# A change to a kernel

A Trainium2 kernel in raw Bass. Each change is traced through the code before it is run; then its result is given, and at the end why.

## The inputs

From the reference program:

~~~python
kernel_name = 'mk_perceiver_d1_seqx_r4_2d76fa'
~~~

The reference program's inputs, by name, type and shape:

~~~text
x: float32 [64, 32, 256]
ctx_1024: float32 [64, 257, 256]
L0_xattn_w_q: float32 [256, 1024]
L0_xattn_w_k: float32 [256, 1024]
L0_xattn_w_v: float32 [256, 1024]
L0_xattn_w_o: float32 [1024, 256]
L0_attn_Wq: float32 [256, 256]
L0_attn_Wk: float32 [256, 256]
L0_attn_Wv: float32 [256, 256]
L0_attn_Wo: float32 [256, 256]
L0_attn_bo: float32 [256]
L0_ffn_w_gate: float32 [704, 256]
L0_ffn_w_up: float32 [704, 256]
L0_ffn_w_down: float32 [256, 704]
~~~

## The kernel

This version passes the check below. Parts that the changes do not touch are left out, as marked.

~~~python
from contextlib import ExitStack
import concourse.bass as bass
from concourse import mybir
P = 128
ALU = mybir.AluOpType
ACT = mybir.ActivationFunctionType
F32 = mybir.dt.float32
U32 = mybir.dt.uint32
BF16 = mybir.dt.bfloat16
AX_X = mybir.AxisListType.X
LN_EPS = 1e-5
MASK_ADD = -10000.0
# ... lines 13 to 20 left out
class Chain:
    def __init__(self, eng, sem, per_tile):
        self.eng, self.sem, self.per_tile = eng, sem, per_tile
    def begin(self, tile):
        self.base, self.n = tile * self.per_tile, 0
    def __call__(self, ins):
        self.n += 1
        assert self.n <= self.per_tile
        ins.then_inc(self.sem, 1)
        self.eng.wait_ge(self.sem, self.base + self.n)
    def later(self, ins):
        self.n += 1
        ins.then_inc(self.sem, 1)
    def sync(self):
        self.eng.wait_ge(self.sem, self.base + self.n)
    def end(self):
        assert self.n == self.per_tile, (self.n, self.per_tile)
def perceiver_layer(nc, x, ctx_1024, xw_q, xw_k, xw_v, xw_o, sw_q, sw_k, sw_v, sw_o, sb_o,
                    w_gate, w_up, w_down, out):
    B, SQ, D = x.shape
    SK = ctx_1024.shape[1]
    XI = xw_q.shape[1]
    F = w_gate.shape[0]
    H = 16
    XD, SD = XI // H, D // H
    N = B * SQ
    T = N // P
    BT = P // SQ
    KD = D // P
    XP = XI // P
    FC = -(-F // P)
    FR = F - (FC - 1) * P
    NB, FB = D // QBLK, F // QBLK
    HG = P // SQ
# ... lines 55 to 70 stand in the diff
        ident = sb("ident", [P, P])
        xwq = sb("xwq", [P, KD, XI])
        xwk = sb("xwk", [P, KD, XI])
        xwv = sb("xwv", [P, KD, XI])
        xwo = sb("xwo", [P, XP, D])
        swq, swk, swv, swo = (sb(n, [P, KD, D]) for n in ("swq", "swk", "swv", "swo"))
        bo_rows = sb("bo_rows", [P, D])
        wgT = sb("wgT", [P, KD, F])
        wuT = sb("wuT", [P, KD, F])
        wdT = sb("wdT", [P, FC, D])
        neg_half = sb("neg_half", [P, T])
        key_mask = sb("key_mask", [P, SK])
# ... lines 83 to 88 stand in the diff
        NS = T - 1 - W0
        WB = -(-NBLK // NS)
        WS = WB * QBLK
        w_raw = sb("w_raw", [P, NS * WS])
        w_cur, w_pow, w_xn = sb("w_cur", [P, WS]), sb("w_pow", [P, WS]), sb("w_xn", [P, WS])
        w_amax, w_scale, w_inv = sb("w_amax", [P, WB]), sb("w_scale", [P, WB]), sb("w_inv", [P, WB])
        s_dw, s_wq = sem("weight_steps"), sem("weight_slice_quantised")
        needs_all_keys = sb("needs_all_keys", [P, 1], mybir.dt.int32)
# ... lines 97 to 99 left out
        a_v = sb("a_v", [P, H, SD + 1])
# ... lines 101 to 108 left out
        SLAB = BT * SK * D // P
        wt_bank = (bank[2], bank[3], bank45[:, 0, :], bank45[:, 1, :], bank67[:, 1, :])
# ... lines 111 to 117 left out
        for c0 in range(0, FC, 2):
            for rows, cs in ((P, [c for c in (c0, c0 + 1) if F - c * P >= P]),
                             (FR, [c for c in (c0, c0 + 1) if F - c * P < P])):
                if cs:
                    groups.append(([(w_down_at + k * F + c * P, rows, P, (i * KD + k) * P)
                                    for i, c in enumerate(cs) for k in range(KD)], rows, len(cs) * D,
                                   wdT[0:rows, cs[0]:cs[-1] + 1, :].rearrange("p c d -> p (c d)")))
        def statistics(part, step):
# ... lines 126 to 129 left out
            nc.vector.tensor_scalar(n_ve[:, t0:t1], n_mv[:, t0:t1, 1], LN_EPS, None, ALU.add).then_inc(s_n_ve, 1)
# ... lines 131 to 151 left out
        def cross_attention():
            with ExitStack() as st1:
                def psb(name, shape, dt=F32):
                    return st1.enter_context(nc.sbuf_tensor("x_" + name, shape, dt))
                NAT = 3
                c_first = psb("keys_in_rows", [P, NAT, D])
                crows = psb("first_keys", [P, KD, T - NAT, BT, SQ])
                call = psb("first_keysT", [P, KD, T - NAT, BT, SQ])
# ... lines 160 to 164 left out
                kb = psb("k_blocks", [P, XP, BT, 2, SQ])
                v = psb("v", [P, XI])
                pr = psb("probs", [P, H, SQ])
                pm, psum_, pinv = psb("pmax", [P, H]), psb("psum", [P, H]), psb("pinv", [P, H])
                pT = psb("probsT", [P, H, SQ])
                oT = psb("oT", [P, XP, BT, SQ])
# ... lines 171 to 182 left out
                s_const, s_const_ready = sem("const_steps"), sem("const_ready")
# ... lines 184 to 196 left out
                s_s, s_sh, s_e, s_p = sem("scores"), sem("shifted"), sem("exp_ready"), sem("probsT_ready")
# ... lines 198 to 206 left out
                ctx_heads = ctx_1024.rearrange("(t f) s d -> f s t d", f=BT)
                ctx_blocks = ctx_1024.rearrange("(t f) s d -> s t f d", f=BT)
                KB = KD * P // 32
                ctx_slabs = ctx_1024.rearrange("b s d -> (b s d)").rearrange("(t p n) -> p t n", t=T, p=P)
                def sp_program(sp):
# ... lines 212 to 214 left out
                    def load_key_rows(part):
                        t0, t1 = NPARTS[part]
                        for f in range(BT):
# ... lines 218 to 262 left out
                def pool_program(pool):
                    def masks():
# ... lines 265 to 267 left out
                        for g in range(HG):
                            rows = slice(g * SQ, (g + 1) * SQ)
                            step(nc.gpsimd.affine_select(out=key_mask[rows, :], in_=key_mask[rows, :],
# ... lines 271 to 275 left out
                    def blanks():
                        if w_down_at + KD * F < w_raw.shape[1]:
                            nc.gpsimd.memset(w_raw[:, w_down_at + KD * F:], 0.0)
                        step(nc.gpsimd.memset(head_rows[:], 1.0))
# ... lines 280 to 285 left out
                        nc.gpsimd.memset(a_v[:], 1.0).then_inc(s_clear, 1)
                        nc.gpsimd.memset(f_hqT[:], 0.0).then_inc(s_clear, 1)
                        nc.gpsimd.memset(key_copies[:], 0.0)
                        step(nc.gpsimd.memset(causal_rows[:], 0.0))
                        step(nc.gpsimd.affine_select(out=causal_rows[0:SQ], in_=causal_rows[0:SQ],
                                                     compare_op=ALU.is_ge, fill=NEG_HUGE, base=0,
                                                     pattern=[[0, BT], [1, SQ]], channel_multiplier=-1))
                        step(nc.gpsimd.affine_select(out=key_copies[:], in_=key_copies[:],
                                                     compare_op=ALU.not_equal, fill=1.0, base=0,
                                                     pattern=[[0, H], [1, SQ]], channel_multiplier=-1))
                        step(nc.gpsimd.affine_select(out=head_rows[:], in_=head_rows[:], compare_op=ALU.is_ge,
# ... lines 297 to 303 stand in the diff
                                            base=0, pattern=[[-1, P]], channel_multiplier=1)
                    step(nc.gpsimd.memset(neg_half[:], -0.5))
                    for part, (t0, t1) in enumerate(PARTS):
                        pool.wait_ge(s_ve, part + 1)
                        nc.gpsimd.tensor_tensor(rstd[:, t0:t1], ve[:, t0:t1], neg_half[:, t0:t1],
                                                ALU.pow).then_inc(s_rstd, 1)
                        if part == 0:
                            masks()
                            blanks()
# ... lines 313 to 315 left out
                def pe_program(pe):
                    def turn(t):
# ... lines 318 to 321 left out
                        if isinstance(t, int) and t < NAT:
                            pe.wait_ge(s_c0[0 if t == 0 else 1], 16 * BT)
# ... lines 324 to 327 left out
                    def project_q(t):
                        if not (isinstance(t, int) and t == 0):
                            pe.wait_ge(s_x1, t)
                        for j in range(XP):
                            for k in range(KD):
                                last = nc.tensor.matmul(bank67[:, j // 4, (j % 4) * P:(j % 4 + 1) * P],
# ... lines 334 to 344 left out
                    def scores(t):
# ... lines 346 to 348 left out
                        for j in range(XP):
                            for b in range(BT):
                                last = nc.tensor.matmul(bank[0][b * SQ:(b + 1) * SQ, j * 2 * SQ:(j + 1) * 2 * SQ],
                                                        qT[:, j, b * SQ:(b + 1) * SQ],
                                                        kb[:, j, b].rearrange("p h k -> p (h k)"),
                                                        start=True, stop=True, tile_position=(0, b * SQ))
                        last.then_inc(s_s, 1)
                    def project_v(t, last_o):
                        if last_o is not None:
                            pe.wait_ge(s_oc, last_o)
                        for half in range(2):
                            for k in range(KD):
                                last = nc.tensor.matmul(bank45[:, half, :], xcT[:, KD + k, :],
# ... lines 362 to 364 left out
                    def weigh(t, spread):
                        pe.wait_ge(s_p, t + 1)
                        pe.wait_ge(s_vc, t + 1)
                        if spread is not None:
                            pe.wait_ge(s_kc, spread + 1)
                            pe.wait_ge(s_kca, spread + 1)
                        for h in range(H):
                            j, half = h // 2, (h % 2) * XD
                            for b in range(BT):
                                rows = slice(b * SQ, (b + 1) * SQ)
                                last = nc.tensor.matmul(bank2345[half:half + XD, b, j * SQ:(j + 1) * SQ],
                                                        v[rows, h * XD:(h + 1) * XD], pT[rows, h, :],
                                                        start=True, stop=True, tile_position=(b * SQ, half))
                        last.then_inc(s_o, 1)
                    def output(t):
                        pe.wait_ge(s_oc, t + 1)
                        for j in range(XP):
                            last = nc.tensor.matmul(bank67[:, 0, 0:D], oT[:, j].rearrange("p b q -> p (b q)"),
# ... lines 383 to 425 left out
                    for n, (parts, rows, width, dst) in enumerate(groups):
# ... lines 427 to 438 left out
                def act_program(act):
# ... lines 440 to 447 left out
                    def copy_q(t):
                        act.wait_ge(s_q, t + 1)
                        act.wait_ge(s_qu, t + 1)
                        nc.scalar.copy(qT[:].rearrange("p (a j) n -> p a (j n)", a=2), bank67[:]).then_inc(s_qc, 1)
# ... lines 452 to 454 left out
                    def copy_v(t):
                        act.wait_ge(s_v, t + 1)
                        nc.scalar.copy(v[:].rearrange("p (a n) -> p a n", a=2), bank45[:]).then_inc(s_vc, 1)
                    def copy_o(t):
                        act.wait_ge(s_o, t + 1)
                        nc.scalar.copy(oT[:].rearrange("p j b q -> p b j q"),
                                       bank2345[:, :, 0:XP * SQ].rearrange("p b (j q) -> p b j q", q=SQ))\
# ... lines 462 to 467 left out
                    def spread_k(t):
                        act.wait_ge(s_k, t + 1)
                        for i in range(2):
                            rows = slice(i * XD, (i + 1) * XD)
                            last = nc.scalar.copy(kb[rows, 4:8, :, i, :].rearrange("p j b k -> p (j b) k"),
                                                  bank[3][rows, :].rearrange("p (n k) -> p n k", k=SQ))
# ... lines 474 to 487 left out
                    for part, (t0, t1) in enumerate(KPARTS):
# ... lines 489 to 503 left out
                    for n, (parts, rows, width, dst) in enumerate(groups):
                        act.wait_ge(s_wt, n + 1)
                        nc.scalar.copy(dst, wt_bank[n % len(wt_bank)][0:rows, 0:width]).then_inc(s_wtc, 1)
                def dve_program(dve):
# ... lines 508 to 512 left out
                    def spread_k(t):
                        dve.wait_ge(s_k, t + 1)
                        for i in range(2):
                            rows = slice(i * XD, (i + 1) * XD)
                            last = nc.vector.tensor_copy(kb[rows, 0:4, :, i, :].rearrange("p j b k -> p (j b) k"),
                                                         bank[2][rows, :].rearrange("p (n k) -> p n k", k=SQ))
                        last.then_inc(s_kc, 1)
                    def softmax_shift(t):
                        dve.wait_ge(s_s, t + 1)
                        step(nc.vector.scalar_tensor_tensor(
                            out=pr[:], in0=bank[0][:].rearrange("p (h k) -> p h k", h=H), scalar=XD ** -0.5,
                            in1=key_mask[:, 0:SQ].unsqueeze(1).to_broadcast([P, H, SQ]),
                            op0=ALU.mult, op1=ALU.add))
                        step(nc.vector.tensor_reduce(pm[:], pr[:], AX_X, ALU.max))
                        nc.vector.tensor_tensor(pr[:], pr[:], pm[:].unsqueeze(2).to_broadcast([P, H, SQ]),
                                                ALU.subtract).then_inc(s_sh, 1)
                    def watch_queries(t):
                        dve.wait_ge(s_qc, t + 1)
                        nc.vector.tensor_reduce(q_red[:], qT[:], AX_X, ALU.max,
# ... lines 532 to 534 left out
                    def watch_context(t):
                        dve.wait_ge(s_sl, 16 * t + 16)
                        slab_step.begin(t)
                        nc.vector.tensor_reduce(c_red[:], slab[:], AX_X, ALU.max,
# ... lines 539 to 542 left out
                    def softmax_divide(t):
                        dve.wait_ge(s_e, t + 1)
                        step(nc.vector.tensor_reduce(psum_[:], pr[:], AX_X, ALU.add))
                        step(nc.vector.reciprocal(pinv[:], psum_[:]))
                        step(nc.vector.tensor_tensor(pr[:], pr[:], pinv[:].unsqueeze(2).to_broadcast([P, H, SQ]),
# ... lines 548 to 550 left out
                    def add_residual(t):
                        dve.wait_ge(s_y, t + 1)
                        nc.vector.tensor_tensor(tile_of(xall, t), bank67[:, 0, 0:D], tile_of(xall, t),
                                                ALU.add).then_inc(s_x1, 1)
# ... lines 555 to 565 left out
                    def row_statistics(part):
# ... lines 567 to 574 left out
                        start(nc.vector.tensor_scalar(ve[:, t0:t1], mv[:, t0:t1, 1], LN_EPS, None, ALU.add))
                        dve.sem_inc(s_ve, 1)
                    def tile_step(t, residual, context, rows, spread, slice_):
# ... lines 578 to 586 left out
                        if rows:
# ... lines 588 to 596 left out
                    start = Chain(dve, s_ln, 3 * len(PARTS))
                    step = Chain(dve, s_d, 2 + 1 + 3)
                    slab_step = Chain(dve, s_dc, 1)
                    w_step = Chain(dve, s_dw, 9)
# ... lines 601 to 612 left out
                    nc.vector.tensor_tensor(wk_abs[:, 0, :], wk_abs[:, 0, :], wk_abs[:, 1, :], ALU.add)\
# ... lines 614 to 643 left out
                    fin = Chain(dve, s_fin, 5)
# ... lines 645 to 649 left out
                    n_step = Chain(dve, s_n, 2)
# ... lines 651 to 655 left out
                    fin(nc.vector.tensor_reduce(tops[0:XP, 1:2], bank[0][0:XP, 0:2], AX_X, ALU.max))
# ... lines 657 to 662 left out
                    fin(nc.vector.tensor_reduce(tops_all[:], bank[1][0:1, 0:2 * P].rearrange("p (i n) -> p i n", n=P),
                                                AX_X, ALU.max))
# ... lines 665 to 673 left out
        def all_keys():
            with ExitStack() as st1:
                def psb(name, shape, dt=F32):
                    return st1.enter_context(nc.sbuf_tensor("g_" + name, shape, dt))
# ... lines 678 to 694 left out
                qz = psb("q_padded", [P, H, SQ])
# ... lines 696 to 698 left out
                neg_max = psb("neg_max", [P, H // HG])
                esum = psb("exp_sum", [P, H // HG])
                einv = psb("exp_inv", [P, H // HG])
# ... lines 702 to 724 left out
                G = H // HG
# ... lines 726 to 728 left out
                keys = bank45
# ... lines 730 to 754 left out
                def pe_program(pe):
                    with failed(pe):
# ... lines 757 to 766 left out
                        with pe.Fori(0, B) as b:
# ... lines 768 to 783 left out
                            for n in range(NKV):
                                if n >= 2:
                                    pe.wait_ge(s_kvc, b * NKV + n)
                                for k in range(KD):
                                    if n < XP:
                                        last = nc.tensor.matmul(bank45[:, n % 2, 0:SK], xwk[:, k, n * P:(n + 1) * P],
                                                                ctxT[:, k, :], start=(k == 0), stop=(k == KD - 1))
                                    else:
                                        c, half = divmod(n - XP, 2)
                                        m = crows(c)
                                        last = nc.tensor.matmul(bank45[0:m, n % 2, 0:VH],
# ... lines 795 to 800 left out
                            def scores(g):
                                for r in range(HG):
                                    h = g * HG + r
                                    last = nc.tensor.matmul(bank[1 + g % 2][r * SQ:(r + 1) * SQ, 0:SK], qz[:, h, :],
                                                            kT[:, h // 2, :], start=True, stop=True,
                                                            tile_position=(0, r * SQ))
                                last.then_inc(s_s, 1)
                            scores(0)
                            for g in range(G):
# ... lines 810 to 818 left out
                                for r in range(HG):
                                    h = g * HG + r
                                    half = (h % 2) * XD
                                    for c in range(KC):
                                        m = crows(c)
                                        last = nc.tensor.matmul(
                                            bank67[half:half + XD, 0, (h // 2) * SQ:(h // 2 + 1) * SQ],
                                            v[0:m, c, h * XD:(h + 1) * XD], pT[0:m, g % 2, c, r * SQ:(r + 1) * SQ],
                                            start=(c == 0), stop=(c == KC - 1), tile_position=(0, half))
# ... lines 828 to 830 left out
                            for j in range(XP):
                                last = nc.tensor.matmul(bank67[0:SQ, 1, 0:D], oT[:, j, :], xwo[:, j, :],
                                                        start=(j == 0), stop=(j == XP - 1))
                            last.then_inc(s_y, 1)
                def act_program(act):
                    with failed(act):
# ... lines 837 to 843 left out
                        with act.Fori(0, B) as b:
                            act.wait_ge(s_ct, b + 2)
                            nc.scalar.copy(ctxT[:], keys[:, :, 0:SK]).then_inc(s_cc, 1)
                            for n in range(NKV):
                                act.wait_ge(s_kv, b * NKV + n + 1)
                                if n < XP:
                                    nc.scalar.copy(kT[:, n, :], bank45[:, n % 2, 0:SK]).then_inc(s_kvc, 1)
                                else:
                                    c, half = divmod(n - XP, 2)
                                    m = crows(c)
                                    nc.scalar.copy(v[0:m, c, half * VH:(half + 1) * VH],
                                                   bank45[0:m, n % 2, 0:VH]).then_inc(s_kvc, 1)
                            for g in range(G):
                                act.wait_ge(s_m, b * G + g + 1)
                                nc.scalar.activation(sc[:, g % 2, :], sc[:, g % 2, :], ACT.Exp,
                                                     bias=neg_max[:, g:g + 1], scale=1.0,
# ... lines 860 to 866 left out
                            nc.scalar.copy(oT[:], bank67[:, 0, 0:XP * SQ].rearrange("p (j q) -> p j q", j=XP))\
# ... lines 868 to 870 left out
                            nc.scalar.copy(y[:], bank67[0:SQ, 1, 0:D]).then_inc(s_yc, 1)
                        act.wait_ge(s_n_shift, 3)
                def dve_program(dve):
                    with failed(dve):
                        dve.wait_ge(s_xl, 16)
                        step = Chain(dve, s_ln, T)
# ... lines 877 to 883 left out
                        nc.vector.tensor_scalar(ve[:], mv[:, :, 1], LN_EPS, None, ALU.add).then_inc(s_ve, 1)
# ... lines 885 to 893 left out
                        step = Chain(dve, s_gd, 3 * G)
                        with dve.Fori(0, B) as b:
                            step.begin(b)
                            dve.wait_ge(s_q, b + 1)
                            for half in range(2):
                                rows = slice(half * XD, (half + 1) * XD)
                                nc.vector.tensor_copy(
                                    qz[rows, :, :].rearrange("p (j o) q -> p o j q", o=2)[:, half],
                                    bank[0][rows, 0:XP * SQ].rearrange("p (j q) -> p j q", j=XP)).then_inc(s_qc, 1)
                            for g in range(G):
                                dve.wait_ge(s_s, b * G + g + 1)
                                step(nc.vector.scalar_tensor_tensor(out=sc[:, g % 2, :], in0=bank[1 + g % 2][:, 0:SK],
                                                                    scalar=XD ** -0.5, in1=key_mask[:],
                                                                    op0=ALU.mult, op1=ALU.add))
                                nc.vector.tensor_reduce(neg_max[:, g:g + 1], sc[:, g % 2, :], AX_X, ALU.max,
# ... lines 909 to 916 left out
                        nc.vector.tensor_tensor(xall[:].rearrange("p t d -> p (t d)"),
                                                xall[:].rearrange("p t d -> p (t d)"),
                                                xnT[:].rearrange("p k n -> p (k n)"), ALU.add).then_inc(s_x1, 1)
# ... lines 920 to 924 left out
                        n_step = Chain(dve, s_n, 1)
                        n_step.begin(2)
                        statistics(2, n_step)
                        shifts(dve, 2)
                return sp_program, pool_program, pe_program, act_program, dve_program
        def rest():
            with ExitStack() as st2:
                def psb(name, shape, dt=F32):
                    return st2.enter_context(nc.sbuf_tensor(name, shape, dt))
# ... lines 934 to 940 stand in the diff
                a_inv = psb("a_inv", [P, H])
                a_o = psb("a_o", [P, D])
                a_oT = psb("a_oT", [P, KD, P])
                a_res = psb("a_res", [P, D])
                f_stats, f_mv, f_ve, f_rstd = psb("f_stats", [P, 6]), psb("f_mv", [P, 2]), psb("f_ve", [P, 1]), \
                    psb("f_rstd", [P, 1])
                f_xn = psb("f_xn", [P, D])
                f_grid_x = psb("f_grid_x", [P, D])
# ... lines 949 to 958 left out
                s_a = sem("a_dve_steps")
                s_fx, s_f = sem("x_dve_steps"), sem("f_dve_steps")
                s_n_xn = sem("n_xn_ready")
                s_n_xt, s_n_xc = sem("n_xn_turned"), sem("n_xnT_ready")
                s_a_qk, s_a_qc, s_a_kb = sem("a_qk_projected"), sem("a_qT_ready"), sem("a_kblocks_ready")
                s_a_v, s_a_vc = sem("a_v_projected"), sem("a_v_ready")
                s_a_s, s_a_sh, s_a_e = sem("a_scores"), sem("a_shifted"), sem("a_exp_ready")
# ... lines 966 to 975 left out
                s_f_g, s_f_u, s_f_th, s_f_h = sem("f_gate"), sem("f_up"), sem("f_tanh_ready"), sem("f_hidden_ready")
                s_f_hq, s_f_ht, s_f_hc = sem("f_hq_ready"), sem("f_hq_turned"), sem("f_hqT_ready")
                s_f_d, s_f_out, s_stored = sem("f_down"), sem("f_out_ready"), sem("out_stored")
                A_STEPS, X_STEPS, F_STEPS = 2, 1 + 2 + 1 + 3 + 2, 2 + 3 + 2
                def steps(eng, step):
                    for t in range(-1, 3):
                        step(t, True, t >= 0, t >= 1, t >= 2, False)
                    with eng.Fori(3, T - 1) as t:
# ... lines 984 to 989 stand in the diff
                    sp.sem_inc(s_stored, 16)
                    with sp.Fori(0, T) as t:
                        sp.wait_ge(s_f_out, t + 2)
                        sp.dma_start(out_dram[:, bass.ds(t, 1), :].rearrange("p o d -> p (o d)"),
                                     f_out[:]).then_inc(s_stored, 16)
                    sp.wait_ge(s_stored, 16 * T + 16)
                def pool_program(pool):
                    def root(ve, rstd, ready, done, t):
                        pool.wait_ge(ready, t + 1)
                        nc.gpsimd.tensor_tensor(rstd[:], ve[:], neg_half[:, 0:1], ALU.pow).then_inc(done, 1)
                    def rescale_x(t):
# ... lines 1001 to 1003 left out
                        nc.gpsimd.tensor_tensor(f_xq[:].rearrange("p (n e) -> p n e", e=QBLK),
                                                f_xn[:].rearrange("p (n e) -> p n e", e=QBLK),
                                                f_scale_x[:].unsqueeze(2).to_broadcast([P, NB, QBLK]),
                                                ALU.mult).then_inc(s_f_xq, 1)
                    def residual(t):
                        pool.wait_ge(s_x2, t + 1)
                        nc.gpsimd.tensor_tensor(a_res[:], xall[:, bass.ds(t, 1), :].rearrange("p o d -> p (o d)"),
                                                bo_rows[:], ALU.add).then_inc(s_a_res, 1)
                    def step(t, project, attend, norm, gate, down):
                        if norm:
                            root(f_ve, f_rstd, s_f_ve, s_f_rstd, t - 1)
                        if attend:
                            residual(t)
                        if norm:
                            rescale_x(t - 1)
                    pool.wait_ge(s_load, 16 * 5)
# ... lines 1020 to 1035 stand in the diff
                            pe.wait_ge(s_a_sh, shifted)
                        if turned is not None:
                            pe.wait_ge(s_n_xc, turned)
                        pe.wait_ge(s_f_hq, t + 1)
                        for c in range(FC):
                            m = P if c < FC - 1 else FR
                            last = nc.tensor.transpose(h_bank[c // 4][0:m, (c % 4) * P:(c % 4 + 1) * P],
                                                       f_hq[:, c * P:c * P + m], ident[:])
                        last.then_inc(s_f_ht, 1)
# ... lines 1045 to 1050 left out
                    def down_product(t, gated):
                        pe.wait_ge(s_f_hc, t + 1)
                        pe.wait_ge(s_f_out, t + 1)
                        if gated is not None:
# ... lines 1055 to 1059 left out
                    def turn_xq(t, projected):
# ... lines 1061 to 1065 left out
                        for k in range(KD):
                            last = nc.tensor.transpose(bank67[:, 1, k * P:(k + 1) * P], f_xq[:, k * P:(k + 1) * P],
                                                       ident[:])
                        last.then_inc(s_f_xt, 1)
                    def gate_up(t, added):
# ... lines 1071 to 1073 left out
                        if added is not None:
                            pe.wait_ge(s_f_out, added)
                        for w, dst, done in ((wgT, bank45, s_f_g), (wuT, bank67, s_f_u)):
                            for k in range(KD):
                                for c0, c1 in ((0, 512), (512, F)):
                                    last = nc.tensor.matmul(dst[:, c0 // 512, 0:c1 - c0], f_xqT[:, k, :],
                                                            w[:, k, c0:c1], start=(k == 0), stop=(k == KD - 1))
                            last.then_inc(done, 1)
                    def values(t):
                        pe.wait_ge(s_x2, t + 1)
# ... lines 1084 to 1098 stand in the diff
                                                        n_xnT[:, k, :], start=(k == 0), stop=(k == KD - 1))
                        last.then_inc(s_a_qk, 1)
                    def project_v(t, hidden):
                        if hidden is not None:
                            pe.wait_ge(s_f_h, hidden)
                        for k in range(KD):
                            last = nc.tensor.matmul(bank67[:, 1, D:2 * D], n_xnT[:, k, :], swv[:, k, :],
                                                    start=(k == 0), stop=(k == KD - 1))
# ... lines 1107 to 1119 left out
                    def step(t, project, attend, norm, gate, down):
                        if attend:
                            scores(t)
                        if gate:
                            turn_xq(t - 2, attend)
                        if norm:
                            output(t - 1)
                        if project:
                            turn_xn(t + 1)
                        if gate:
                            gate_up(t - 2, t - 2 if down else None)
# ... lines 1131 to 1137 stand in the diff
                            down_product(t - 3, t - 1 if gate else None)
                        if project:
                            project_v(t + 1, t - 1 if gate else None)
                        if attend:
                            turn_o(t)
                    pe.wait_ge(s_load, 16 * 5)
                    steps(pe, step)
                def act_program(act):
# ... lines 1146 to 1153 left out
                    def normalise_n(t):
# ... lines 1155 to 1159 left out
                        nc.scalar.activation(n_xn[:], xall[:, bass.ds(t, 1), :].rearrange("p o d -> p (o d)"),
                                             ACT.Identity, bias=n_shift[:, bass.ds(t, 1)],
                                             scale=n_rstd[:, bass.ds(t, 1)]).then_inc(s_n_xn, 1)
# ... lines 1163 to 1165 left out
                    def exp(t):
                        act.wait_ge(s_a_sh, t + 1)
                        nc.scalar.activation(a_s[:], a_s[:], ACT.Exp).then_inc(s_a_e, 1)
                    def copy_xq(t):
                        act.wait_ge(s_f_xt, t + 1)
                        nc.scalar.copy(f_xqT[:], turned(bank67[:, 1, :], KD)).then_inc(s_f_xc, 1)
                    def tanh(t):
                        act.wait_ge(s_f_g, t + 1)
                        nc.scalar.activation(f_th[:], bank45[:].rearrange("p a n -> p (a n)")[:, 0:F], ACT.Tanh,
                                             scale=0.5).then_inc(s_f_th, 1)
                    def grid(scaled, out, ready, done, t):
                        act.wait_ge(ready, t + 1)
                        nc.scalar.activation(out, scaled, ACT.Square, scale=GRID_SLOPE).then_inc(done, 1)
# ... lines 1179 to 1188 stand in the diff
                        nc.scalar.copy(a_v[:, :, 0:SD], bank67[:, 1, D:2 * D].rearrange("p (h d) -> p h d", h=H))\
                            .then_inc(s_a_vc, 1)
                    def copy_oT(t):
                        act.wait_ge(s_a_ot, t + 1)
                        nc.scalar.copy(a_oT[:], turned(bank[0][:, :], KD)).then_inc(s_a_otc, 1)
                    def step(t, project, attend, norm, gate, down):
                        if project:
                            normalise_n(t + 1)
                        if gate:
                            copy_xq(t - 2)
                        if gate and not attend:
                            tanh(t - 2)
                        if project:
                            copy_xn(t + 1)
                        if attend:
                            exp(t)
                        if gate and attend:
                            tanh(t - 2)
                        if norm:
                            grid(f_xn[:], f_grid_x[:], s_f_xs, s_f_xg, t - 1)
                        if down:
                            copy_h(t - 3)
                        if project:
                            copy_qk(t + 1)
                        if gate:
                            grid(f_hn[:], f_grid[:], s_f_hs, s_f_hg, t - 2)
                        if project:
                            copy_v(t + 1)
                        if attend:
                            copy_oT(t)
                    steps(act, step)
                def dve_program(dve):
                    dve.sem_inc(s_x2, 1)
                    dve.sem_inc(s_f_out, 1)
                    a_step = Chain(dve, s_a, A_STEPS)
                    x_step = Chain(dve, s_fx, X_STEPS)
                    f_step = Chain(dve, s_f, F_STEPS)
                    def tile_of(t):
                        return xall[:, bass.ds(t, 1), :].rearrange("p o d -> p (o d)")
                    def blocks(a):
                        return a.rearrange("p (n e) -> p n e", e=QBLK)
                    def add_out(t):
                        dve.wait_ge(s_f_d, t + 1)
# ... lines 1232 to 1242 stand in the diff
                            dve.wait_ge(s_a_res, t)
# ... lines 1244 to 1250 stand in the diff
                            dve.sem_inc(s_x2, 1)
                            x_step(nc.vector.bn_stats(f_stats[:], tile_of(t - 1)))
                            dve.sem_inc(s_f_st, 1)
                            x_step(nc.vector.bn_aggr(f_mv[:], f_stats[:]))
                            nc.vector.tensor_scalar(f_ve[:], f_mv[:, 1:2], LN_EPS, None, ALU.add).then_inc(s_f_ve, 1)
                        if attend:
                            dve.wait_ge(s_a_e, t + 1)
                            nc.vector.transpose(a_sT[:], a_s[:]).then_inc(s_a_st, 1)
                        if norm:
                            if gate:
# ... lines 1261 to 1267 left out
                        if gate:
                            f_step.begin(t - 2)
                            dve.wait_ge(s_f_th, t - 1)
                            f_step.later(nc.vector.scalar_tensor_tensor(
                                out=f_h[:], in0=f_th[:], scalar=1.0,
                                in1=bank45[:].rearrange("p a n -> p (a n)")[:, 0:F], op0=ALU.add, op1=ALU.mult))
                        if norm:
                            dve.wait_ge(s_f_xg, t)
                            to_grid(nc, x_step, f_xn[:], f_grid_x[:])
                        if gate:
                            f_step.sync()
                            dve.wait_ge(s_f_u, t - 1)
                            f_step.later(nc.vector.scalar_tensor_tensor(
                                out=f_h[:], in0=f_h[:], scalar=0.5,
                                in1=bank67[:].rearrange("p a n -> p (a n)")[:, 0:F], op0=ALU.mult, op1=ALU.mult))
                        if norm:
                            from_grid(nc, x_step, f_xn[:], f_grid_x[:])
                        if gate:
                            f_step.sync()
                            dve.sem_inc(s_f_h, 1)
                            f_step.later(nc.vector.tensor_reduce(f_amax[:], blocks(f_h[:]), AX_X, ALU.max,
                                                                 apply_absolute_value=True))
                        if norm:
# ... lines 1291 to 1293 left out
                        if gate:
                            f_step.sync()
                            f_step(nc.vector.tensor_scalar(f_scale[:], f_amax[:], 1.0 / 6.0, 1e-12, ALU.mult, ALU.max))
                            f_step(nc.vector.reciprocal(f_inv[:], f_scale[:]))
                            in_units(nc, blocks(f_h[:]), f_inv[:], FB, blocks(f_hn[:]), s_f_hs)
                        if attend:
                            dve.wait_ge(s_a_o, t + 1)
                            heads = bank[1][:, 0:H * (SD + 1)].rearrange("p (h d) -> p h d", h=H)
                            a_step(nc.vector.reciprocal(a_inv[:].unsqueeze(2), heads[:, :, SD:SD + 1]))
                            nc.vector.tensor_tensor(a_o[:].rearrange("p (h d) -> p h d", h=H), heads[:, :, 0:SD],
# ... lines 1304 to 1320 stand in the diff
        stages = cross_attention(), all_keys(), rest()
        with nc.Block() as block:
            @block.sync
            def _(sp):
                for sp_program, _, _, _, _ in stages:
                    sp_program(sp)
            @block.gpsimd
            def _(pool):
                for _, pool_program, _, _, _ in stages:
# ... lines 1330 to 1342 left out
def block_scales(nc, step, w, amax, scale, inv):
    step(nc.vector.tensor_reduce(amax, w, AX_X, ALU.max, apply_absolute_value=True))
    step(nc.vector.tensor_scalar(scale, amax, 1.0 / 6.0, 1e-12, ALU.mult, ALU.max))
    step(nc.vector.reciprocal(inv, scale))
def scale_blocks(nc, step, w, xn, amax, scale, inv, nb):
    block_scales(nc, step, w, amax, scale, inv)
    step(nc.vector.tensor_tensor(xn, w, inv.unsqueeze(2).to_broadcast([P, nb, QBLK]), ALU.mult))
def take_exponents(nc, step, xn, p2):
    step.sync()
    step.later(nc.vector.tensor_scalar(p2.bitcast(U32), xn.bitcast(U32), EXPONENT_BITS, None, ALU.bitwise_and))
def take_magic(nc, step, p2):
    step.sync()
    step.later(nc.vector.tensor_scalar(p2, p2, 1.0, ROUND_MAGIC, ALU.max, ALU.mult))
def add_magic(nc, step, xn, p2):
    step.sync()
    step.later(nc.vector.scalar_tensor_tensor(out=xn, in0=xn, scalar=BELOW_ONE, in1=p2, op0=ALU.mult, op1=ALU.add))
def subtract_magic(nc, step, xn, p2):
    step.sync()
    step.later(nc.vector.tensor_tensor(xn, xn, p2, ALU.subtract))
def in_units(nc, w, inv, nb, out, done):
    nc.vector.scalar_tensor_tensor(out=out, in0=w, scalar=BELOW_ONE,
                                   in1=inv.unsqueeze(2).to_broadcast([P, nb, QBLK]),
                                   op0=ALU.mult, op1=ALU.mult).then_inc(done, 1)
def to_grid(nc, step, xn, square):
    step.later(nc.vector.scalar_tensor_tensor(out=xn, in0=square, scalar=GRID_BASE, in1=xn,
                                              op0=ALU.add, op1=ALU.subtract))
def from_grid(nc, step, xn, square):
    step.sync()
    step.later(nc.vector.scalar_tensor_tensor(out=xn, in0=square, scalar=GRID_BASE, in1=xn,
                                              op0=ALU.add, op1=ALU.subtract))
def rescale(nc, step, xn, scale, nb, out, done):
    step.sync()
    nc.vector.tensor_tensor(out, xn, scale.unsqueeze(2).to_broadcast([P, nb, QBLK]), ALU.mult).then_inc(done, 1)
def round_blocks(nc, step, xn, p2, scale, nb, out, done):
# ... lines 1377 to 1380 left out
    rescale(nc, step, xn.rearrange("p (n e) -> p n e", e=QBLK), scale, nb, out, done)
# ... lines 1382 to 1384 left out
def kernel(**inputs):
# ... lines 1386 to 1395 left out
    for i, (shape, dtype) in enumerate(_OUTS):
# ... lines 1397 to 1402 left out
~~~

## The check

Each version is built for the chip and then run in the instruction-level simulator with its race detector on. The run must end, and the outputs must be finite and agree with the reference within bounds. A version can fail by a data race, a semaphore race, a deadlock, NaN or inf, wrong values, a read of memory that it has not written, or a refusal by the build. The simulator fills memory that was never written with NaN and refuses most reads of bytes that still belong to an earlier tile.

## Change 1, to the kernel above

~~~diff
--- before.py
+++ after.py
@@ -55,16 +55,17 @@
     KC = -(-SK // P)
     KR = SK - (KC - 1) * P
     HT = P // SD
+    RG = P // 32
+    RH = 32 // SD
+    GH = H // RG
     with ExitStack() as ctx:
         def sb(name, shape, dt=F32):
             return ctx.enter_context(nc.sbuf_tensor(name, shape, dt))
         def sem(name):
             return ctx.enter_context(nc.semaphore(name))
-        bank = [ctx.enter_context(nc.psum_tensor(f"bank{i}", [P, 512], F32)) for i in range(2)]
-        bank2345 = ctx.enter_context(nc.psum_tensor("bank2345", [P, 4, 512], F32))
-        bank += [bank2345[:, 0, :], bank2345[:, 1, :]]
-        bank45 = bank2345[:, 2:4, :]
-        bank67 = ctx.enter_context(nc.psum_tensor("bank67", [P, 2, 512], F32))
+        banks = ctx.enter_context(nc.psum_tensor("bank", [P, 8, 512], F32))
+        bank = [banks[:, i, :] for i in range(4)]
+        bank2345, bank45, bank67 = banks[:, 2:6, :], banks[:, 4:6, :], banks[:, 6:8, :]
         x_dram = x.rearrange("b s d -> (b s) d").rearrange("(t p) d -> p t d", p=P)
         out_dram = out.rearrange("b s d -> (b s) d").rearrange("(t p) d -> p t d", p=P)
         y_scratch = nc.dram_tensor("y_scratch", (N, D), F32, kind="Internal").ap()
@@ -83,6 +84,7 @@
         causal_rows = sb("causal_rows", [P, BT, SQ], BF16)
         key_copies = sb("key_copies", [P, H, SQ], BF16)
         head_rows = sb("head_rows", [P, HT])
+        turn_rows = head_rows[:, 0:RH]
         xall = sb("xall", [P, T, D])
         NBLK = 2 * FC * NB + KD * FB
         W0 = 2
@@ -297,7 +299,12 @@
                                                      fill=0.0, base=0, pattern=[[-SD, HT]], channel_multiplier=1))
                         step(nc.gpsimd.affine_select(out=head_rows[:], in_=head_rows[:], compare_op=ALU.is_ge,
                                                      fill=0.0, base=SD - 1, pattern=[[SD, HT]], channel_multiplier=-1))
-                    step = Chain(pool, s_const, 8 + HG + 2 + 2 - 1)
+                        n = HT // 2
+                        while n >= RH:
+                            step(nc.gpsimd.tensor_tensor(head_rows[:, 0:n], head_rows[:, 0:n], head_rows[:, n:2 * n],
+                                                         ALU.add))
+                            n //= 2
+                    step = Chain(pool, s_const, 8 + HG + 2 + 2 - 1 + (HT // RH).bit_length() - 1)
                     step.begin(0)
                     step(nc.gpsimd.memset(ident[:], 0.0))
                     nc.gpsimd.affine_select(out=ident[:], in_=ident[:], compare_op=ALU.not_equal, fill=1.0,
@@ -934,7 +941,7 @@
                 n_xn = psb("n_xn", [P, D])
                 n_xnT = psb("n_xnT", [P, KD, P])
                 a_qT = psb("a_qT", [P, KD, P])
-                a_kb = psb("a_kblocks", [P, KD, BT, HT, SQ])
+                a_kb = psb("a_kblocks", [P, KD, BT, RH, SQ])
                 a_s = psb("a_s", [P, H, SQ])
                 a_sT = psb("a_sT", [P, H, SQ])
                 a_m = psb("a_m", [P, H])
@@ -984,6 +991,9 @@
                         step(t, True, True, True, True, True)
                     for t in range(T - 1, T + 3):
                         step(t, False, t < T, t <= T, t <= T + 1, True)
+                score_at = 512 - GH * SQ
+                score_bank = banks[:, 0:RG, score_at:512]
+                heads_as_scored = [j * HT + g * RH + i for g in range(RG) for j in range(KD) for i in range(RH)]
                 h_bank = (bank[2], bank[0][:, 2 * P:])
                 down_bank = bank45[:, 1, 2 * P:2 * P + D]
                 def sp_program(sp):
@@ -1020,16 +1030,22 @@
                     steps(pool, step)
                 def pe_program(pe):
                     def scores(t):
-                        nc.tensor.matmul(bank[2][:], causal_rows[:].rearrange("p b q -> p (b q)"),
-                                         key_copies[:].rearrange("p h k -> p (h k)"), start=True, stop=False)
-                        pe.wait_ge(s_a_kb, t + 1)
-                        pe.wait_ge(s_a_qc, t + 1)
+                        for g in range(RG):
+                            if g == 3:
+                                pe.wait_ge(s_a_kb, t + 1)
+                                pe.wait_ge(s_a_qc, t + 1)
+                            nc.tensor.matmul(score_bank[:, g, :], causal_rows[:].rearrange("p b q -> p (b q)"),
+                                             key_copies[:, 0:GH, :].rearrange("p h k -> p (h k)"),
+                                             start=True, stop=False)
                         for j in range(KD):
                             for b in range(BT):
-                                last = nc.tensor.matmul(bank[2][b * SQ:(b + 1) * SQ, j * HT * SQ:(j + 1) * HT * SQ],
-                                                        a_qT[:, j, b * SQ:(b + 1) * SQ],
-                                                        a_kb[:, j, b].rearrange("p h k -> p (h k)"),
-                                                        start=False, stop=(j == KD - 1), tile_position=(0, b * SQ))
+                                for g in range(RG):
+                                    rows = slice(g * 32, (g + 1) * 32)
+                                    last = nc.tensor.matmul(
+                                        score_bank[b * SQ:(b + 1) * SQ, g, j * RH * SQ:(j + 1) * RH * SQ],
+                                        a_qT[rows, j, b * SQ:(b + 1) * SQ],
+                                        a_kb[rows, j, b].rearrange("p h k -> p (h k)"),
+                                        start=False, stop=(j == KD - 1), tile_position=(g * 32, b * SQ))
                         last.then_inc(s_a_s, 1)
                     def turn_h(t, shifted, turned):
                         if shifted is not None:
@@ -1084,15 +1100,17 @@
                         pe.wait_ge(s_a_vc, t + 1)
                         pe.wait_ge(s_a_st, t + 1)
                         pe.sem_inc(s_a_begun, 1)
-                        for h in range(H):
+                        for n, h in enumerate(heads_as_scored):
                             for b in range(BT):
                                 rows = slice(b * SQ, (b + 1) * SQ)
                                 last = nc.tensor.matmul(bank[1][rows, h * (SD + 1):(h + 1) * (SD + 1)],
-                                                        a_sT[rows, h, :], a_v[rows, h, :], start=True, stop=True,
+                                                        a_sT[rows, n, :], a_v[rows, h, :], start=True, stop=True,
                                                         tile_position=(b * SQ, b * SQ))
                         last.then_inc(s_a_o, 1)
-                    def project_qk(t):
+                    def project_qk(t, shifted):
                         pe.wait_ge(s_n_xc, t + 1)
+                        if shifted is not None:
+                            pe.wait_ge(s_a_sh, shifted)
                         for c, (w, j) in enumerate(((swq, 0), (swq, 1), (swk, 0), (swk, 1))):
                             for k in range(KD):
                                 last = nc.tensor.matmul(bank[3][:, c * P:(c + 1) * P], w[:, k, j * P:(j + 1) * P],
@@ -1131,7 +1149,7 @@
                         if down:
                             turn_h(t - 3, t + 1 if attend else None, t + 2 if project else None)
                         if project:
-                            project_qk(t + 1)
+                            project_qk(t + 1, t + 1 if attend else None)
                         if attend:
                             values(t)
                         if down:
@@ -1179,10 +1197,10 @@
                     def copy_qk(t):
                         act.wait_ge(s_a_qk, t + 1)
                         nc.scalar.mul(a_qT[:], turned(bank[3][:, :], KD), D ** -0.5).then_inc(s_a_qc, 1)
-                        for h in range(HT):
+                        for i in range(RH):
                             last = nc.scalar.activation(
-                                a_kb[:, :, :, h, :], bank[3][:, KD * P:].rearrange("p (j b k) -> p j b k", j=KD, b=BT),
-                                ACT.Copy, scale=head_rows[:, h:h + 1])
+                                a_kb[:, :, :, i, :], bank[3][:, KD * P:].rearrange("p (j b k) -> p j b k", j=KD, b=BT),
+                                ACT.Copy, scale=turn_rows[:, i:i + 1])
                         last.then_inc(s_a_kb, 1)
                     def copy_v(t):
                         act.wait_ge(s_a_v, t + 1)
@@ -1232,11 +1250,13 @@
                         dve.wait_ge(s_stored, 16 * t + 16)
                         nc.vector.tensor_tensor(f_out[:], down_bank, tile_of(t), ALU.add).then_inc(s_f_out, 1)
                     def step(t, project, attend, norm, gate, down):
+                        last_gate = gate and not norm
                         if attend:
                             a_step.begin(t)
                             dve.wait_ge(s_a_s, t + 1)
-                            a_scores = bank[2][:].rearrange("p (h k) -> p h k", h=H)
-                            a_step.later(nc.vector.tensor_reduce(a_m[:], a_scores, AX_X, ALU.max))
+                            a_scores = score_bank.rearrange("p g (n k) -> p g n k", k=SQ)
+                            a_top = a_m[:].rearrange("p (g n) -> p g n", g=RG)
+                            a_step.later(nc.vector.tensor_reduce(a_top, a_scores, AX_X, ALU.max))
                         if norm:
                             x_step.begin(t - 1)
                             dve.wait_ge(s_a_y, t)
@@ -1244,7 +1264,8 @@
                             x_step.later(nc.vector.tensor_tensor(tile_of(t - 1), bank[1][:, 0:D], a_res[:], ALU.add))
                         if attend:
                             a_step.sync()
-                            nc.vector.tensor_tensor(a_s[:], a_scores, a_m[:].unsqueeze(2).to_broadcast([P, H, SQ]),
+                            nc.vector.tensor_tensor(a_s[:].rearrange("p (g n) k -> p g n k", g=RG), a_scores,
+                                                    a_top.unsqueeze(3).to_broadcast([P, RG, GH, SQ]),
                                                     ALU.subtract).then_inc(s_a_sh, 1)
                         if norm:
                             x_step.sync()
@@ -1304,17 +1325,17 @@
                                                     a_inv[:].unsqueeze(2).to_broadcast([P, H, SD]),
                                                     ALU.mult).then_inc(s_a_oc, 1)
                             a_step.end()
-                        if down and (attend or not gate):
+                        if down and not last_gate:
                             add_out(t - 3)
                         if gate:
                             dve.wait_ge(s_f_hg, t - 1)
                             to_grid(nc, f_step, f_hn[:], f_grid[:])
                             from_grid(nc, f_step, f_hn[:], f_grid[:])
-                            if down and not attend:
+                            if last_gate:
                                 dve.wait_ge(s_f_ht, t - 2)
                             rescale(nc, f_step, blocks(f_hn[:]), f_scale[:], FB, blocks(f_hq[:]), s_f_hq)
                             f_step.end()
-                        if down and gate and not attend:
+                        if last_gate:
                             add_out(t - 3)
                     steps(dve, step)
                 return sp_program, pool_program, pe_program, act_program, dve_program
~~~

### Trace

1. Inventory.
- Allocation: one PSUM tensor `banks` [P, 8, 512]. `bank[0..3]`, `bank2345`, `bank45` and `bank67` become views. New names RG, RH, GH.
- `turn_rows`: a view of `head_rows`.
- Pool: halving adds on `head_rows`, and the `s_const` chain length.
- `a_kb`: HT becomes RH.
- `score_bank`, `heads_as_scored`: columns `score_at:512` of banks 0..RG-1.
- `scores`: one seed per bank, row-tiled products, waits moved to g == 3.
- `values`: `a_sT` index n.
- `project_qk`: new wait on `s_a_sh`.
- `copy_qk`: RH masks.
- DVE `step`: reduce and subtract read `score_bank`.
- DVE tail: `last_gate` alters when `add_out` and the `s_f_ht` wait happen.

2. Sizes. `project_qk` uses j in 0, 1 and four P-wide blocks in one bank, so KD = 2 and D = 256. H = 16 gives SD = 16 and HT = 8. `bank[2][:]` held H*SQ columns, so SQ = 32 and BT = 4. Then RG = 4, RH = 2, GH = 4, `score_at` = 384. Eight banks of 2 KiB fill PSUM exactly, and the views keep the old numbering 0,1 | 2..5 | 6,7.

3. Do the masks cover the right heads? `head_rows[:, h]` is 1 on partitions 16h..16h+15. The loop runs n = 4 (columns 0:4 += 4:8) and n = 2 (0:2 += 2:4), then n = 1 stops it. Column i is then 1 where the local head is congruent to i mod 2. Two steps were added, and `(8 // 2).bit_length() - 1` = 2. Each `step` waits for its own increment, so Pool in-place order is closed. The operands are SBUF, legal for Pool.

4. Do the products match? For group g, rows 32g..32g+31 of chunk j hold heads 8j+2g and 8j+2g+1. Output columns are j*64 + i*32, so slot n = 4g + 2j + i. First: n = 0, head 0. Middle: n = 6 (g=1, j=1, i=0), head 10. Last: n = 15 (g=3, j=1, i=1), head 15. `heads_as_scored` has the same g, j, i nesting. `values` reads `a_sT[rows, n, :]` against `a_v[rows, h, :]` and writes head h's columns. Numerically this is consistent.

5. Are `has_written` bits right? Each seed has `start=True` on its own bank over 128 partitions, setting columns 384:512. The products use `start=False` on those columns. Row tile g writes only bank g, so no two row tiles of the product share a bank. The causal seed is equal for every head, so `key_copies[:, 0:GH, :]` suffices.

6. Are DVE operands legal? `a_scores` is [P, 4, 4, 32], reduced on X into [P, 4, 4]. The subtract broadcasts the same shape. There is one PSUM input in each, and output goes to SBUF. Legal.

7. Bank 3. Seed g = 3 and the products come after `s_a_kb` and `s_a_qc` reach t+1, so ACT has left bank 3. `project_qk(t+1)` overwrites bank 3 after `s_a_sh >= t+1`. For t = 0 that increment needs `scores(0)`, which is issued earlier, and for norm steps `s_a_y` from `output(t-1)`, also issued earlier. No cycle there.

8. Bank 2. `turn_h(t-3)` waits for `s_a_sh`. The next `scores` follows `down_product`, whose `s_f_hc` wait covers ACT's copy. Closed.

9. Bank 0 at a step boundary. PE step t ends with `turn_o(t)`. ACT then does `nc.scalar.copy(a_oT[:], turned(bank[0][:, :], KD))` after `s_a_ot`, reading bank 0. PE step t+1 opens with `scores(t+1)`, whose g = 0 seed writes `banks[:, 0, 384:512]` with no wait before it. Might the g == 3 wait help? It stands after the g = 0 seed, and `copy_qk(t+1)` is issued by ACT before `copy_oT(t)`, so it would not cover that copy anyway. The removed arrangement put this seed in bank 2. With t = 0: `turn_o(0)` completes, ACT starts reading bank 0, PE issues the `scores(1)` seed on all four quadrants of bank 0. Nothing orders the two. Columns 0:256 against 384:512 are disjoint bytes, yet the Trainium skill (PSUM page) says any two engines on one bank × quadrant at once collide, disjoint columns included.

10. Bank 1 within a step. After `scores(t)`, DVE runs `tensor_reduce(a_top, a_scores, ...)`, reading banks 0..3. PE continues with `turn_xq(t-2)` if gate, then `output(t-1)`. DVE later reads `bank[1][:, 0:D]` as that output after `s_a_y >= t`. At t = 1, gate is false, so PE goes from `scores(1)` to `output(0)`, writing bank 1. Could `output` wait for the reduce? Its body is left out and no changed line adds one. It could not wait for `s_a_sh >= t+1`, because DVE raises that only after its own `dve.wait_ge(s_a_y, t)`. `a_step.later` raises only `s_a`, and no printed PE line waits on `s_a`. So DVE's read of bank 1 and PE's write of bank 1 can also overlap. The old scores in bank 2 did not meet this.

11. Does the surrounding code treat banks as the unit? `project_v` writes `bank67[:, 1, D:2 * D]` after `pe.wait_ge(s_f_h, hidden)`, though DVE's hidden read ends at column F-512 of that bank. That fits protection of the bank rather than bytes alone. The bank of `turn_xn` is left out; it stays undecided.

12. DVE tail. At t = T norm holds, so `last_gate` is false and `add_out(T-3)` precedes the rescale. Its `s_f_d` wait implies `turn_h(T-3)` is done with `f_hq`. `s_f_h` is already raised for `down_product`. At t = T+1 norm is false, and the explicit `s_f_ht >= T-1` wait closes the same reuse. No deadlock appears.

13. Weighing. Head mapping, mask folding, accumulation bits, chain counts and tail all hold. Two unordered pairs remain: ACT's `copy_oT` against the first seed in bank 0, and DVE's reduce against `output` in bank 1. The first recurs each step; its bytes are disjoint, so only a bank-level rule catches it. The forecast is a PSUM bank conflict reported as a data race, before any value is compared.

Verdict before the run: it fails with a data race (chance of passing: 12 in 100).

### Result

The version failed with a data race.

~~~text
PsumBankConflict: PSUM bank conflict (core 0): PE WRITE(bank) and the earlier DVE READ(bank) both use PSUM bank 0, partitions 0-31, and nothing orders them: the earlier instruction is DVE instruction #458 and engine PE is only synchronized with DVE instructions through #457.
Prior Instruction I-3579 : DVE TensorReduce wait:S[a_scores]>=1 out=[dt.float32@a_m_set:[[16, 128], [1, 16]]] in=[dt.float32@bank_set+384:[[4096, 128], [512, 4], [32, 4], [1, 32]]] op=AluOpType.max axis=AxisListType.X  update:S[a_dve_steps]++1
Current Instruction I-1401 :  PE Matmult wait:S[n_xn_ready]>=2 out=[dt.float32@bank_set:[[4096, 128], [1, 128]]] in=[dt.float32@ident_set:[[128, 128], [1, 128]], dt.float32@n_xn_set:[[256, 128], [1, 128]]] start_tensor_calc=True stop_tensor_calc=True is_transpose=True tile_size=(128, 128) tile_position=(0, 0) 
~~~

## Trying a fix

DVE instruction #458, the `a_scores` reduce that waits for `a_scores` >= 1, reads banks 0 to 3. The PE transpose of `n_xn`, waiting for `n_xn_ready` >= 2, is `turn_xn(1)` in step 0 and writes bank 0; PE knows DVE only through #457. Using `banks[:, 0:RG, score_at:512]` for scores set this off, because only `turn_h` and `project_qk` wait for `s_a_sh`. PE must wait before `output` and `turn_xn`. DVE must then subtract before waiting for `s_a_y`, otherwise the two deadlock. That placement also closes bank 1 (step 10). Step 9's separate pair needs `s_a_otc` before the next seed.

~~~diff
--- before.py
+++ after.py
@@ -1141,4 +1141,6 @@
                         if gate:
                             turn_xq(t - 2, attend)
+                        if attend:
+                            pe.wait_ge(s_a_sh, t + 1)
                         if norm:
                             output(t - 1)
@@ -1159,4 +1161,5 @@
                         if attend:
                             turn_o(t)
+                            pe.wait_ge(s_a_otc, t + 1)
                     pe.wait_ge(s_load, 16 * 5)
                     steps(pe, step)
@@ -1258,4 +1261,8 @@
                             a_top = a_m[:].rearrange("p (g n) -> p g n", g=RG)
                             a_step.later(nc.vector.tensor_reduce(a_top, a_scores, AX_X, ALU.max))
+                            a_step.sync()
+                            nc.vector.tensor_tensor(a_s[:].rearrange("p (g n) k -> p g n k", g=RG), a_scores,
+                                                    a_top.unsqueeze(3).to_broadcast([P, RG, GH, SQ]),
+                                                    ALU.subtract).then_inc(s_a_sh, 1)
                         if norm:
                             x_step.begin(t - 1)
@@ -1263,10 +1270,4 @@
                             dve.wait_ge(s_a_res, t)
                             x_step.later(nc.vector.tensor_tensor(tile_of(t - 1), bank[1][:, 0:D], a_res[:], ALU.add))
-                        if attend:
-                            a_step.sync()
-                            nc.vector.tensor_tensor(a_s[:].rearrange("p (g n) k -> p g n k", g=RG), a_scores,
-                                                    a_top.unsqueeze(3).to_broadcast([P, RG, GH, SQ]),
-                                                    ALU.subtract).then_inc(s_a_sh, 1)
-                        if norm:
                             x_step.sync()
                             dve.sem_inc(s_x2, 1)
~~~

Both score reads on DVE finish before PE reuses banks 0 and 1, and the ACT copy leaves bank 0 before the next seed. DVE reaches the subtract from `scores(t)` and earlier steps alone, so the new wait closes no printed cycle. Chain counts stay the same. The remaining risk is a left-out wait, or a user of banks 0 to 3 that relied on the old order; the printed lines make that unlikely. Chance of passing: 86 in 100.

The patched version passed the check.

The pass confirms that the reported pair is ordered and that the DVE order ends without deadlock; it was not run on a chip. The patch cures the fault, giving up the overlap of `output` and `turn_xn` with the score reads. No run tested the `s_a_otc` wait alone. The try's "only `turn_h` and `project_qk` wait for `s_a_sh`" holds for PE's printed lines alone: ACT's `exp` waits too. Naming `turn_xn(1)` rests partly on its left-out body.

## Why change 1 failed

The rule that decides comes from the message and from the Trainium skill's PSUM page: two engines on one bank and quadrant must be ordered, even where their columns are disjoint. Before change 1 the scores stood in bank 2 alone. There `turn_h`'s wait for `s_a_sh` and, before the next seed, the wait for `s_a_st` in `values` protected them; DVE raises `s_a_st` only after its subtract and ACT's `exp`. On a chip an overlap raises `PSUM_COLLISION` and gives wrong data, disjoint columns included, so it is harmful there.

The trace in hindsight. The forecast was right, but neither named pair is the reported one. Step 10 found the mechanism, the unguarded reduce over banks 0 to 3, yet paired it with `output` in bank 1. Step 11 left "the bank of `turn_xn`" undecided; the message gives bank 0.

Step 13 is false: "Two unordered pairs remain"; the message adds a third. Step 8 covers bank 2 only where `down` is True; for t = 0 to 2 neither `turn_h` nor `down_product` runs, and `project_qk`'s wait guards the bank.

Step 9's pair, `copy_oT(0)` against the `scores(1)` seed, is unordered in the printed lines, but no run reported it. Step 10's pair is likely, since `output`'s body is left out. The patched version orders both, by the waits for `s_a_otc` and `s_a_sh`. The printed reduce shape, [512, 4], [32, 4], [1, 32] at +384, confirms RG, GH, SQ and `score_at` of step 2.

To carry over. When a PSUM tile is spread over more banks, list for each newly used bank every engine's accesses in the same and the next step. For each pair from different engines that shares a quadrant, unless both are far apart through another chain of waits, find the wait or chain of waits that orders it, even where the columns are disjoint.
